# A change to a kernel

A Trainium2 kernel in raw Bass. Each change is traced through the code before it is run; then its result is given, and at the end why.

## The inputs

From the reference program:

~~~python
kernel_name = 'mk_conv_seq_d2_conv_nhwc256_r2_12be40'
~~~

The reference program's inputs, by name, type and shape:

~~~text
x: float32 [16, 32, 32, 128]
L0_conv_w_perc: float32 [384, 1, 3, 3]
L0_conv_b_perc: float32 [384]
L0_conv_w_up1: float32 [256, 384, 1, 1]
L0_conv_b_up1: float32 [256]
L0_conv_w_up2: float32 [128, 256, 1, 1]
L0_conv_b_up2: float32 [128]
L0_conv_w_qkv: float32 [384, 128]
L0_conv_b_qkv: float32 [384]
L1_conv_gamma: float32 [128]
L1_conv_beta: float32 [128]
L1_conv_Wq: float32 [128, 128]
L1_conv_bq: float32 [128]
L1_conv_Wk: float32 [128, 128]
L1_conv_bk: float32 [128]
L1_conv_Wv: float32 [128, 128]
L1_conv_bv: float32 [128]
L1_conv_Wp: float32 [128, 128]
L1_conv_bp: float32 [128]
~~~

## The kernel

This version passes the check below. Parts that the changes do not touch are left out, as marked.

~~~python
from contextlib import ExitStack
import concourse.bass as bass
from concourse import mybir
F32 = mybir.dt.float32
F32R = mybir.dt.float32r
ALU = mybir.AluOpType
ACT = mybir.ActivationFunctionType
AX = mybir.AxisListType
B, H, W, C = 16, 32, 32, 128
PIX = H * W
TILES = PIX // 128
HALF = PIX // 2
# ... lines 13 to 18 left out
WIN = 6 * WP
# ... lines 20 to 25 left out
CONST_W = 128 + WIN + 128
class Count:
    def __init__(self, handle, per_image, unit=1):
        self.handle, self.per_image, self.unit = handle, per_image, unit
    def after(self, n, e):
        value = n * (self.per_image * self.unit) + (e + 1) * self.unit
        return self.handle, max(value, 0) if isinstance(value, int) else value
# ... lines 33 to 79 left out
def is_last(n):
    return isinstance(n, int) and n == B - 1
# ... lines 82 to 87 left out
    before = USES[:USES.index((user, x, m, bank))]
# ... lines 89 to 93 left out
def conv_seq_kernel(nc, ins, out):
    ctx = ExitStack()
    with ctx:
# ... lines 97 to 107 left out
        ident, mask, group_avg = const[:, 0:128], const[:, 128:128 + WIN], const[:, 128 + WIN:CONST_W]
# ... lines 109 to 112 left out
        gamma, beta, bq1, bk1, bv1 = (cols[:, 9 + k:10 + k] for k in range(5))
# ... lines 114 to 136 left out
        v_tok = sb("v_tok", [128, TILES, 128])
        zeros = sb("zeros", [128, 256 - 2 * W], mybir.dt.bfloat16)
        nm0 = sb("nm0", [128, TILES])
        sum0 = sb("sum0", [128, TILES])
        rec0 = sb("rec0", [128, TILES])
# ... lines 142 to 144 left out
        pt = sb("pt", [128, 2 * W + TILES * WINDOW])
# ... lines 146 to 149 left out
        moments = sb("moments", [128, 2])
        g_mom = sb("g_mom", [128, 2])
        gn = sb("gn", [128, 5])
        neg_var, var_eps, rstd, gn_a, gn_nb = (gn[:, k:k + 1] for k in range(5))
# ... lines 154 to 158 left out
        vv_at = region("vv_mem", 2 * TILES * 128)
        vv_t = placed("vv_t", [128, TILES, 128], vv_at)
        nm1 = sb("nm1", [128, TILES])
        sum1 = sb("sum1", [128, TILES])
        rec1 = sb("rec1", [128, TILES])
        e = [sb(f"e_{k}", [128, PIX]) for k in range(2)]
        e_by_keys = [sb(f"e_by_keys_{k}", [128, PIX]) for k in range(2)]
        et_at = region("et_mem", 2 * TILES * HALF)
        et = placed("et", [128, TILES, PIX], et_at)
        wc_f = placed("wc_f", [128, NT, 3, D], et_at)
        w_up1_t = placed("w_up1_t", [128, 3, D], et_at + 4 * NT * 3 * D)[:, :, :]
        diag = placed("diag", [128, 2, 3, 3, 128], et_at + 4 * (NT + 1) * 3 * D)
        xp_one = placed("xp_one", [128, HP, WP], et_at)
        u_one = placed("u_one", [128, 2, QUADS, 4, W], et_at + 4 * (NT + 1) * 3 * D)
        d2_one = placed("d2_one", [128, 4, QUADS, W], vv_at)
        d4_one = placed("d4_one", [128, 2, QUADS, W], vv_at + 4 * 4 * QUADS * W)
        r_tok = sb("r_tok", [128, 4, 128])
        a_all = sb("a_all", [128, HALF])
        bp_row = sb("bp_row", [128, 128])
        ps_s = ctx.enter_context(nc.psum_tensor("ps_s", [128, PIX], F32))
        ps_t = ctx.enter_context(nc.psum_tensor("ps_t", [128, PIX], F32))
        work_all = ctx.enter_context(nc.psum_tensor("work", [128, 4 * HALF], F32))
        work = [work_all[:, k * HALF:(k + 1) * HALF] for k in range(4)]
        def bank(user, idx, n):
            return work[bank_number(user, idx, n)]
        def score_tile(n, t):
            return (ps_s, ps_t)[t % 2]
        x_loaded = count("x_loaded", 4, 16)
# ... lines 187 to 193 stand in the diff
        t_hi_ready, t_lo_ready = count("t_hi_ready", 3), count("t_lo_ready", 3)
        taken, u_step = count("taken", 2), count("u_step", 10)
        g_ready, g_hi_ready, g_lo_ready = count("g_ready", 4), count("g_hi_ready", 4), count("g_lo_ready", 4)
        h_ready, h_hi_ready, h_lo_ready = count("h_ready", 2), count("h_hi_ready", 2), count("h_lo_ready", 2)
        q_ready, k_ready, v_ready = count("q_ready", 2), count("k_ready", 2), count("v_ready", 2)
        max0_ready, p0_ready, rec0_ready, p0n_ready = (
            count("max0_ready", 4), count("p0_ready", 4), count("rec0_ready", 4), count("p0n_ready", 4))
        pt_ready, halo_turned = count("pt_ready", 4), count("halo_turned", 4)
        y_ready, stat_ready = count("y_ready", 2), count("stat_ready", 2)
        gn_step = count("gn_step", 7)
        rstd_ready = count("rstd_ready", 1)
        xn_ready, xn_hi_ready, xn_lo_ready = (
            count("xn_ready", 2), count("xn_hi_ready", 2), count("xn_lo_ready", 2))
        qq_hi_ready, qq_lo_ready = count("qq_hi_ready", 2), count("qq_lo_ready", 2)
        kk_hi_ready, kk_lo_ready = count("kk_hi_ready", 2), count("kk_lo_ready", 2)
        vv_ready, r_tok_ready = count("vv_ready", 2), count("r_tok_ready", 2)
        max1_ready, e_ready, et_ready = count("max1_ready", 8), count("e_ready", 8), count("et_ready", 8)
        written, moved = ([count(f"{name}_{k}", 4, 16) for k in range(2)] for name in ("written", "moved"))
        a_ready, rec1_ready, o_ready = count("a_ready", 4), count("rec1_ready", 2), count("o_ready", 2)
        ident_loaded, taps_loaded, cols_loaded, up1_loaded, const_loaded, loads = (
            count(name, 1, 16) for name in ("ident_loaded", "taps_loaded", "cols_loaded", "up1_loaded", "const_loaded", "loads"))
        unit_ready = count("unit_ready", 4)
        diag_ready, fold_ready = count("diag_ready", 2), count("fold_ready", 2)
        bv_spread = count("bv_spread", 1)
        first_ready, chunk_ready, wc_hi_ready, wc_lo_ready = (
            count("first_ready", 3), count("chunk_ready", 3), count("wc_hi_ready", NT), count("wc_lo_ready", NT))
        made, zeroed, cleared, scaled = count("made", 1), count("zeroed", 1), count("cleared", 1), count("scaled", 1)
        w2_hi_ready, w2_ready, w0_hi_ready, w0_ready = (
            count("w2_hi_ready", 1), count("w2_ready", 1), count("w0_hi_ready", 1), count("w0_ready", 1))
        w1_hi_ready, w1_ready, vp_ready, biases_ready = (
            count("w1_hi_ready", 1), count("w1_ready", 1), count("vp_ready", 1), count("biases_ready", 1))
        FREED_BY = dict(conv=u_step, up2=h_ready, q=q_ready, k=k_ready, v=v_ready,
                        at=pt_ready, av=y_ready, gn=gn_step, qq=qq_lo_ready, kk=kk_lo_ready,
                        vv=vv_ready, pv=a_ready, pj=o_ready)
        FREED_BY["as"] = max0_ready
        def bank_free(user, idx, n):
            return read_by(*previous_user(user, idx, n))
        def read_by(u, x, n):
            if x >= 0 and u == "gn":
                x = 2
# ... lines 234 to 239 stand in the diff
            return xp_one if is_one(n) else xp
        def u_of(n):
            return u_one if is_one(n) else u
        def d2_of(n):
            return d2_one if is_one(n) else d2
        def d4_of(n):
            return d4_one if is_one(n) else d4
        def inside(padded, half):
            return padded[:, 1 + half * ROWS:1 + (half + 1) * ROWS, 1:1 + W]
        def own_at(u):
            return 2 * W + u * WINDOW
        def own_windows(x, j):
            at = own_at(2 * j)
            return x[:, at:at + 2 * WINDOW].rearrange("p (g c) -> p g c", c=WINDOW)[:, :, 0:128]
        def left_blocks(x, j):
            at = own_at(2 * j + 1) - W
            return x[0:W, at - 160:at - 160 + 2 * WINDOW].rearrange("p (g c) -> p g c", c=WINDOW)[:, :, 160:WINDOW]
        def right_blocks(x, j):
            at = 2 * j * WINDOW
            return x[96:128, at:at + 2 * WINDOW].rearrange("p (g c) -> p g c", c=WINDOW)[:, :, 0:W]
        x_view = ins["x"].rearrange("b r w c -> w b r c")
        out_view = out.rearrange("b (t r) w c -> (r w) (b t) c", r=4)
# ... lines 262 to 279 left out
        def _(sp):
# ... lines 281 to 296 left out
            def store(n, k):
                sp.wait_ge(*o_ready.after(n, k))
                sp.dma_start(out_view[:, bass.ds(n * TILES + 4 * k, 4), :], r_tok[:, :, :]).then_inc(stored.handle, 16)
# ... lines 300 to 303 left out
            def move_out(n, t):
                sp.wait_ge(*e_ready.after(n, t))
                sp.dma_start(e_blocks[t % 4].rearrange("(a q m) -> q a m", a=4, q=128),
                             e[t % 2][:, :].rearrange("q (a m) -> q a m", a=4)).then_inc(written[t % 2].handle, 16)
            def move_in(n, t):
                sp.wait_ge(*written[t % 2].after(n, t // 2))
                sp.dma_start(e_by_keys[t % 2][:, :], e_blocks[t % 4].rearrange("(p c) -> p c", p=128)) \
                  .then_inc(moved[t % 2].handle, 16)
# ... lines 312 to 354 left out
            def drain_program():
# ... lines 356 to 377 left out
                move_out(B - 2, 3)
                move_in(B - 2, 2)
                move_out(B - 2, 4)
                store(B - 3, 1)
                move_in(B - 2, 3)
                move_out(B - 2, 5)
                move_in(B - 2, 4)
                move_out(B - 2, 6)
                move_in(B - 2, 5)
                move_out(B - 2, 7)
                move_in(B - 2, 6)
                move_in(B - 2, 7)
                move_out(B - 1, 0)
                move_out(B - 1, 1)
                move_in(B - 1, 0)
                store(B - 2, 0)
                move_out(B - 1, 2)
                move_in(B - 1, 1)
                move_out(B - 1, 3)
                move_in(B - 1, 2)
                move_out(B - 1, 4)
                move_in(B - 1, 3)
# ... lines 400 to 411 stand in the diff
        @block.tensor
        def _(te):
            def mm3(dst, w_pair, x_pair, first=True, last=True):
                (wh, wl), (xh, xl) = w_pair, x_pair
                te.matmul(dst, wh, xl, start=first, stop=False)
                te.matmul(dst, wl, xh, start=False, stop=False)
                return te.matmul(dst, wh, xh, start=False, stop=last)
            def conv(n, k):
                te.wait_ge(*t_lo_ready.after(n, k // 2))
                te.wait_ge(*bank_free("conv", k, n))
                if is_first(n):
                    te.wait_ge(*wc_lo_ready.after(0, k))
                for m in range(2):
                    dst = bank("conv", k, n)[:, m * 256:(m + 1) * 256]
                    for dx in range(3):
                        xs = [t[:, k, dx:dx + W, :].rearrange("p w q -> p (w q)") for t in (t_hi_mem, t_lo_mem)]
                        ws = [wc[:, k, dx, m * 128:(m + 1) * 128] for wc in (wc_hi, wc_lo)]
                        mm = mm3(dst, ws, xs, dx == 0, dx == 2)
                mm.then_inc(pe["conv"].handle, 1)
            def up2(n, half):
                te.wait_ge(*g_lo_ready.after(n, 2 * half + 1))
                te.wait_ge(*bank_free("up2", half, n))
                if is_first(n):
                    te.wait_ge(*w2_ready.after(0, 0))
                for m in range(2):
                    mm = mm3(bank("up2", half, n)[:, :], (w2_hi[:, m, :], w2_lo[:, m, :]),
                             (g_hi[:, m, :], g_lo[:, m, :]), m == 0, m == 1)
                mm.then_inc(pe["up2"].handle, 1)
# ... lines 440 to 455 left out
            def v(n, half):
# ... lines 457 to 460 left out
                for t in range(4):
                    at = half * HALF + t * 128
                    mm = te.matmul(bank("v", half, n)[:, t * 128:(t + 1) * 128], h[:, at:at + 128], w_v[:, :],
                                   start=True, stop=True)
                mm.then_inc(pe["v"].handle, 1)
            def local_scores(n, j):
# ... lines 467 to 471 left out
                for u in range(2):
                    t = 2 * j + u
                    dst = bank("as", j, n)[:, u * WIN:(u + 1) * WIN]
                    mm = te.matmul(dst, q_all[:, t * 128:(t + 1) * 128], kp[:, 4 * t:4 * t + 6, :].rearrange("p r w -> p (r w)"),
                                   start=True, stop=True)
                mm.then_inc(pe["as"].handle, 1)
            def local_probs_t(n, j):
                te.wait_ge(*p0n_ready.after(n, j))
                te.wait_ge(*bank_free("at", j, n))
                for u in range(2):
                    mm = te.transpose(bank("at", j, n)[:, u * 128:(u + 1) * 128], pn[:, u, W:W + 128], ident)
                mm.then_inc(pe["at"].handle, 1)
# ... lines 484 to 501 left out
            def group_moments(n):
                te.wait_ge(*gn_step.after(n, 1))
# ... lines 504 to 506 left out
                te.matmul(bank("gn", 0, n)[:, 0:2], group_avg, moments[:, :], start=True, stop=True) \
# ... lines 508 to 512 left out
            def vv(n, half):
                te.wait_ge(*xn_ready.after(n, half))
                te.wait_ge(*bank_free("vv", half, n))
                for t in range(4):
                    pix = slice((4 * half + t) * 128, (4 * half + t + 1) * 128)
                    mm = te.transpose(bank("vv", half, n)[:, t * 128:(t + 1) * 128], y[:, pix], ident)
                mm.then_inc(pe["vv"].handle, 1)
            def output_projection(n, half):
                te.wait_ge(*a_ready.after(n, 2 * half + 1))
                te.wait_ge(*bank_free("pj", half, n))
                if is_first(n):
                    te.wait_ge(*vp_ready.after(0, 0))
                for t in range(4):
                    mm = te.matmul(bank("pj", half, n)[:, t * 128:(t + 1) * 128], a_all[:, t * 128:(t + 1) * 128], w_vp[:, :],
                                   start=True, stop=True)
                mm.then_inc(pe["pj"].handle, 1)
            def scores(n, t):
                te.wait_ge(*qq_lo_ready.after(n, t // 4))
                if is_first(n) and t == 0:
                    te.wait_ge(*vp_ready.after(0, 0))
                    te.wait_ge(*biases_ready.after(0, 0))
                te.wait_ge(*kk_lo_ready.after(n, 1))
                te.wait_ge(*e_ready.after(n, t - 2))
                for half in range(2):
                    keys = slice(half * HALF, (half + 1) * HALF)
# ... lines 538 to 543 stand in the diff
                te.wait_ge(*vv_ready.after(n, 1))
                te.wait_ge(*bank_free("pv", j, n))
                for kt in range(TILES):
                    mm = te.matmul(bank("pv", j, n)[:, 0:256], vv_t[:, kt, :], et[:, kt, pixels_],
                                   start=kt == 0, stop=kt == TILES - 1)
                mm.then_inc(pe["pv"].handle, 1)
            def fold(k):
                te.wait_ge(*up1_loaded.after(0, 0))
                te.wait_ge(*diag_ready.after(0, k))
                for dx in range(3):
                    for j in range(3):
                        mm = te.matmul(folded[k][:, dx, :], diag[:, k, j, dx, :], w_up1_t[:, j, :],
                                       start=(j == 0), stop=(j == 2))
                mm.then_inc(fold_ready.handle, 1)
            def make_weights():
                te.wait_ge(*cols_loaded.after(0, 0))
                te.wait_ge(*unit_ready.after(0, 3))
                te.wait_ge(loads.handle, 16 * N_LOADS)
                te.matmul(ps_s[:, 0:128], wv_t, wl1[:, 3, :], start=True, stop=True)
                te.wait_ge(*bv_spread.after(0, 0))
                te.matmul(ps_s[:, 128:256], bv_wide, wl1[:, 3, :], start=True, stop=True)
                for m in range(2):
                    for j in range(3):
                        mm = te.matmul(ps_s[:, 256 + m:257 + m], w_up1_t[:, j, m * 128:(m + 1) * 128],
                                       b_perc[:, j:j + 1], start=(j == 0), stop=(j == 2))
                mm.then_inc(made.handle, 1)
# ... lines 570 to 711 left out
            def drain_program():
# ... lines 713 to 770 left out
                local_probs_t(B - 1, 3)
                scores(B - 2, 6)
                local_values(B - 1, 1)
                values(B - 2, 0)
                group_moments(B - 1)
                values(B - 2, 1)
                scores(B - 2, 7)
                qq(B - 1, 0)
                kk(B - 1, 0)
                kk(B - 1, 1)
                output_projection(B - 2, 0)
                qq(B - 1, 1)
                scores(B - 1, 0)
                scores(B - 1, 1)
                scores(B - 1, 2)
                values(B - 2, 2)
                scores(B - 1, 3)
                scores(B - 1, 4)
                values(B - 2, 3)
                output_projection(B - 2, 1)
                scores(B - 1, 5)
                scores(B - 1, 6)
                vv(B - 1, 0)
# ... lines 794 to 799 stand in the diff
                values(B - 1, 3)
                output_projection(B - 1, 1)
            run(te, fill_program, turn_program, drain_program)
        @block.scalar
        def _(act):
            def t_hi_part(n, k):
                two = slice(2 * k, 2 * k + 2)
                act.wait_ge(*(t_ready.after(n, k - 1) if k else t_one_ready.after(n, 0)))
                act.wait_ge(*pe["conv"].after(n - 1, 2 * k + 1))
                act.activation(t_hi_mem[:, two, 1:1 + W, :], t_f_mem[:, two, 1:1 + W, :], ACT.Copy).then_inc(t_hi_ready.handle, 1)
            def take(n, k, row):
                act.wait_ge(*pe["conv"].after(n, k))
                if is_one(n):
                    act.wait_ge(*fold_ready.after(0, 1))
                else:
                    act.wait_ge(*g_lo_ready.after(n - 1, 3))
                act.activation(u_of(n)[:, :, :, row, :], bank("conv", k, n)[:, :]
                               .rearrange("p (m w r) -> p m r w", m=2, r=QUADS), ACT.Copy).then_inc(taken.handle, 1)
            def u_half(n, k):
                return u_of(n)[:, k % 2, (k // 2) * 4:(k // 2) * 4 + 4].rearrange("p g r w -> p (g r w)")
            def gelu(n, k):
                m = k % 2
                act.wait_ge(*u_step.after(n, 9))
                if is_first(n):
                    act.wait_ge(*biases_ready.after(0, 0))
                act.activation(u_half(n, k), u_half(n, k), ACT.Gelu, bias=b_hid[:, m:m + 1]).then_inc(g_ready.handle, 1)
            def g_hi_part(n, k):
                act.wait_ge(*g_ready.after(n, k))
                act.wait_ge(*pe["up2"].after(n, k // 2 - 1))
                act.activation(g_hi[:, k % 2, :], u_half(n, k), ACT.Copy).then_inc(g_hi_ready.handle, 1)
            def h_hi_half(n, k):
# ... lines 831 to 834 left out
                act.activation(h_hi[:, :], h[:, cols_], ACT.Copy).then_inc(h_hi_ready.handle, 1)
            def q_half(n, k):
# ... lines 837 to 840 left out
                act.activation(q_all[:, k * HALF:(k + 1) * HALF], bank("q", k, n)[:, :], ACT.Identity, bias=bq0_s) \
                   .then_inc(q_ready.handle, 1)
            def k_half(n, k):
# ... lines 844 to 847 left out
                act.activation(inside(kp, k), bank("k", k, n)[:, :].rearrange("p (r w) -> p r w", r=ROWS),
                               ACT.Identity, bias=b_qkv[:, 1:2]).then_inc(k_ready.handle, 1)
            def local_exp(n, j):
                act.wait_ge(*max0_ready.after(n, j))
                for u in range(2):
                    t, tile = 2 * j + u, p0[:, 2 * (j % 2) + u]
                    ins_ = act.activation(tile, tile, ACT.Exp, bias=nm0[:, t:t + 1], scale=-1.0, accum_out=sum0[:, t:t + 1])
                ins_.then_inc(p0_ready.handle, 1)
            def local_scale(n, j):
# ... lines 857 to 859 left out
                for u in range(2):
                    t = 2 * j + u
                    ins_ = act.activation(pn[:, u, :].rearrange("p (r w) -> p r w", r=6), p0[:, 2 * (j % 2) + u, :, 1:1 + W],
                                          ACT.Copy, scale=rec0[:, t:t + 1])
                ins_.then_inc(p0n_ready.handle, 1)
            def pt_pair(n, j):
# ... lines 866 to 869 left out
                act.activation(own_windows(pt, j), bank("at", j, n)[:, 0:256].rearrange("p (u c) -> p u c", u=2), ACT.Copy) \
                   .then_inc(pt_ready.handle, 1)
            def xn_hi_half(n, k):
                cols_ = slice(k * HALF, (k + 1) * HALF)
                act.wait_ge(*xn_ready.after(n, k))
                act.wait_ge(*pe["qq"].after(n - 1, 1))
                act.wait_ge(*pe["kk"].after(n - 1, 1))
                act.activation(xn_hi[:, cols_], y[:, cols_], ACT.Copy).then_inc(xn_hi_ready.handle, 1)
            def qq_hi_half(n, k):
                act.wait_ge(*pe["qq"].after(n, k))
                act.wait_ge(*pe["s"].after(n - 1, 7))
                act.activation(qq_hi[:, k * HALF:(k + 1) * HALF], bank("qq", k, n)[:, :], ACT.Identity, bias=bq1_s) \
                   .then_inc(qq_hi_ready.handle, 1)
            def kk_hi_half(n, k):
                act.wait_ge(*pe["kk"].after(n, k))
                act.wait_ge(*pe["s"].after(n - 1, 7))
                act.activation(kk_hi[:, k * HALF:(k + 1) * HALF], bank("kk", k, n)[:, :], ACT.Identity, bias=bk1) \
                   .then_inc(kk_hi_ready.handle, 1)
            def vv_half(n, k):
                act.wait_ge(*pe["vv"].after(n, k))
                act.wait_ge(*r_tok_ready.after(n - 1, k))
                act.wait_ge(*pe["pv"].after(n - 1, 3))
                act.activation(vv_t[:, 4 * k:4 * k + 4, :], bank("vv", k, n)[:, :].rearrange("p (t c) -> p t c", t=4),
                               ACT.Copy).then_inc(vv_ready.handle, 1)
# ... lines 894 to 905 stand in the diff
                pixels_ = a_all[:, (j % 2) * 256:(j % 2 + 1) * 256].rearrange("p (t i q) -> p t q i", t=2, q=4)
                act.activation(pixels_, bank("pv", j, n)[:, 0:256].rearrange("p (t q i) -> p t q i", t=2, q=4), ACT.Copy) \
                   .then_inc(a_ready.handle, 1)
            def scale_biases():
                act.wait_ge(*cols_loaded.after(0, 0))
                act.activation(bq0_s, b_qkv[:, 0:1], ACT.Copy, scale=SCALE)
                act.activation(bq1_s, bq1, ACT.Copy, scale=SCALE).then_inc(scaled.handle, 1)
            def row_2_first():
                act.wait_ge(*up1_loaded.after(0, 0))
                act.wait_ge(*taps_loaded.after(0, 0))
                for dx in range(3):
                    act.activation(tap_row_2[:, dx, :], w_up1_t[:, 0, :], ACT.Copy,
                                   scale=wperc[:, 0, 2, dx:dx + 1]).then_inc(first_ready.handle, 1)
            def wc_hi_unit(k):
                if k < 4:
                    act.wait_ge(*unit_ready.after(0, k))
                elif k == 4:
                    act.wait_ge(*fold_ready.after(0, 0))
                else:
                    act.wait_ge(*chunk_ready.after(0, 2))
                act.activation(wc_hi[:, k], units[k], ACT.Copy, scale=WINO_SCALE[k]).then_inc(wc_hi_ready.handle, 1)
            def w2_hi_part():
                act.wait_ge(loads.handle, 16 * N_LOADS)
                act.activation(w2_hi[:, :, :], w_up2, ACT.Copy) \
                   .then_inc(w2_hi_ready.handle, 1)
            def w0_hi_part():
                act.wait_ge(loads.handle, 16 * N_LOADS)
                act.activation(w0_hi[:, 0, :], w_qk[:, 0, :], ACT.Copy, scale=SCALE)
                act.activation(w0_hi[:, 1, :], w_qk[:, 1, :], ACT.Copy) \
                   .then_inc(w0_hi_ready.handle, 1)
            def w1_hi_part():
                act.wait_ge(loads.handle, 16 * N_LOADS)
                act.activation(w1_hi[:, 0, :], wl1[:, 0, :], ACT.Copy, scale=SCALE)
                act.activation(w1_hi[:, 1, :], wl1[:, 1, :], ACT.Copy).then_inc(w1_hi_ready.handle, 1)
            def w_vp_part():
                act.wait_ge(*made.after(0, 0))
                act.activation(w_vp[:, :], ps_s[:, 0:128], ACT.Copy).then_inc(vp_ready.handle, 1)
# ... lines 943 to 1127 left out
            def drain_program():
# ... lines 1129 to 1190 left out
                vv_half(B - 2, 1)
                pt_pair(B - 1, 3)
                exp(B - 2, 5)
                exp(B - 2, 6)
                a_part(B - 2, 0)
                xn_hi_half(B - 1, 0)
                xn_hi_half(B - 1, 1)
                a_part(B - 2, 1)
                qq_hi_half(B - 1, 0)
                kk_hi_half(B - 1, 0)
                kk_hi_half(B - 1, 1)
                exp(B - 2, 7)
                qq_hi_half(B - 1, 1)
                exp(B - 1, 0)
                exp(B - 1, 1)
                exp(B - 1, 2)
                a_part(B - 2, 2)
                exp(B - 1, 3)
                a_part(B - 2, 3)
                exp(B - 1, 4)
                vv_half(B - 1, 0)
                exp(B - 1, 5)
# ... lines 1213 to 1218 stand in the diff
                a_part(B - 1, 3)
            run(act, fill_program, turn_program, drain_program)
        @block.gpsimd
        def _(pool):
            def minus(dst, full, hi):
                return pool.tensor_tensor(dst, full, hi, ALU.subtract)
            def differences(n):
                pool.wait_ge(*xp_ready.after(n, 1))
                for r in (1, 2, 0, 3):
                    ins_ = pool.tensor_tensor(d2_of(n)[:, r], xp_of(n)[:, r + 2:r + 31:4, 1:1 + W],
                                              xp_of(n)[:, r:r + 29:4, 1:1 + W], ALU.subtract)
                    if r in (2, 3):
                        ins_.then_inc(d_ready.handle, 1)
            def transform(n):
                pool.wait_ge(*t_mid_ready.after(n, 0))
                pool.wait_ge(*pe["conv"].after(n - 1, 1))
                low, high = (d4_of(n)[:, k] for k in range(2))
                pool.tensor_tensor(t_f[:, 0, :, 1:1 + W], high, low, ALU.add)
                pool.tensor_tensor(t_f[:, 1, :, 1:1 + W], high, low, ALU.subtract).then_inc(t_one_ready.handle, 1)
            def t_lo_part(n, k):
                two = slice(2 * k, 2 * k + 2)
                pool.wait_ge(*t_hi_ready.after(n, k))
# ... lines 1241 to 1251 left out
            def inverse_deviation(n):
                pool.wait_ge(*gn_step.after(n, 4))
                pool.tensor_tensor(rstd, var_eps, minus_half[:, :], ALU.pow).then_inc(rstd_ready.handle, 1)
# ... lines 1255 to 1258 left out
            def residual(n, k):
# ... lines 1260 to 1266 left out
                pool.tensor_tensor(r_tok[:, :, :], vv_t[:, four, :], bp_row[:, :].rearrange("p (a c) -> p a c", a=1)
                                   .broadcast_to([128, 4, 128]), ALU.add).then_inc(r_tok_ready.handle, 1)
# ... lines 1269 to 1367 left out
        def _(dve):
# ... lines 1369 to 1377 left out
            def transform_even(n):
                dve.wait_ge(*xp_ready.after(n, 1))
                x, d = xp_of(n), d4_of(n)
                dve.scalar_tensor_tensor(d[:, 0], x[:, 1:30:4, 1:1 + W], -4.0, x[:, 3:32:4, 1:1 + W], ALU.mult, ALU.add)
                dve.scalar_tensor_tensor(d[:, 1], x[:, 2:31:4, 1:1 + W], -4.0, x[:, 4:33:4, 1:1 + W], ALU.mult, ALU.add) \
                   .then_inc(t_mid_ready.handle, 1)
            def transform_two(n):
# ... lines 1385 to 1387 left out
                for k, two in ((2, 2.0), (3, -2.0)):
                    ins_ = dve.scalar_tensor_tensor(t_f[:, k, :, 1:1 + W], d[:, 1], two, d[:, 2], ALU.mult, ALU.add)
                ins_.then_inc(t_ready.handle, 1)
            def transform_ends(n):
# ... lines 1392 to 1394 left out
                for k in range(2):
                    ins_ = dve.scalar_tensor_tensor(t_f[:, 4 + k, :, 1:1 + W], d[:, k], -4.0, d[:, 2 + k],
                                                    ALU.mult, ALU.add)
# ... lines 1398 to 1404 left out
            def diagonal(k):
# ... lines 1406 to 1408 left out
                dve.tensor_tensor(diag[:, k], ident.rearrange("p (a b c) -> p a b c", a=1, b=1).broadcast_to([128, 3, 3, 128]),
                                  taps, ALU.mult).then_inc(diag_ready.handle, 1)
            def row_2_rest():
                for dx in range(3):
                    acc = tap_row_2[:, dx, :]
                    dve.wait_ge(*first_ready.after(0, dx))
                    step(dve.scalar_tensor_tensor(acc, w_up1_t[:, 1, :], wperc[:, 1, 2, dx:dx + 1], acc,
                                                  ALU.mult, ALU.add))
                    dve.scalar_tensor_tensor(acc, w_up1_t[:, 2, :], wperc[:, 2, 2, dx:dx + 1], acc,
                                             ALU.mult, ALU.add).then_inc(chunk_ready.handle, 1)
            def near_units():
                dve.wait_ge(*fold_ready.after(0, 0))
                dve.wait_ge(*chunk_ready.after(0, 2))
                step(dve.tensor_tensor(units[0], folded[0], tap_row_2, ALU.add))
                dve.wait_ge(*fold_ready.after(0, 1))
                step(dve.tensor_tensor(units[1], units[0], folded[1], ALU.subtract))
                dve.tensor_tensor(units[0], units[0], folded[1], ALU.add).then_inc(unit_ready.handle, 2)
            def far_units():
                dve.wait_ge(*chunk_ready.after(0, 2))
                step(dve.scalar_tensor_tensor(units[2], tap_row_2, 4.0, folded[0], ALU.mult, ALU.add))
                dve.wait_ge(*fold_ready.after(0, 1))
                step(dve.scalar_tensor_tensor(units[3], folded[1], -2.0, units[2], ALU.mult, ALU.add))
                dve.scalar_tensor_tensor(units[2], folded[1], 2.0, units[2], ALU.mult, ALU.add).then_inc(unit_ready.handle, 2)
            def wc_lo_unit(k):
                dve.wait_ge(*wc_hi_ready.after(0, k))
                dve.scalar_tensor_tensor(wc_lo[:, k], units[k], WINO_SCALE[k], wc_hi[:, k].bitcast(F32),
                                         ALU.mult, ALU.subtract) \
                   .then_inc(wc_lo_ready.handle, 1)
            def w2_lo_part():
                dve.wait_ge(*w2_hi_ready.after(0, 0))
                dve.tensor_tensor(w2_lo[:, :, :], w_up2,
                                  w2_hi[:, :, :].bitcast(F32), ALU.subtract).then_inc(w2_ready.handle, 1)
            def w0_lo_part():
                dve.wait_ge(*w0_hi_ready.after(0, 0))
                dve.scalar_tensor_tensor(w0_lo[:, 0, :], w_qk[:, 0, :], SCALE, w0_hi[:, 0, :].bitcast(F32),
                                         ALU.mult, ALU.subtract)
                dve.tensor_tensor(w0_lo[:, 1, :], w_qk[:, 1, :], w0_hi[:, 1, :].bitcast(F32), ALU.subtract).then_inc(w0_ready.handle, 1)
            def w1_lo_part():
                dve.wait_ge(*w1_hi_ready.after(0, 0))
                dve.scalar_tensor_tensor(w1_lo[:, 0, :], wl1[:, 0, :], SCALE, w1_hi[:, 0, :].bitcast(F32),
                                         ALU.mult, ALU.subtract)
                dve.tensor_tensor(w1_lo[:, 1, :], wl1[:, 1, :], w1_hi[:, 1, :].bitcast(F32), ALU.subtract) \
# ... lines 1451 to 1454 left out
            def biases():
                dve.wait_ge(*vp_ready.after(0, 0))
                dve.tensor_tensor(bp_row[:, :], ps_s[:, 128:256], bp_row[:, :], ALU.add)
                dve.tensor_tensor(b_hid, ps_s[:, 256:258], b_up1, ALU.add).then_inc(biases_ready.handle, 1)
            def product(n, k):
                return bank("conv", k, n)[:, :].rearrange("p (m w r) -> p m r w", m=2, r=QUADS)
            def sum_and_difference(n, k, sum_row, difference_row):
# ... lines 1462 to 1465 left out
                dve.tensor_tensor(u[:, :, :, sum_row, :], row, product(n, k), ALU.add).then_inc(u_step.handle, 1)
                dve.tensor_tensor(row, row, product(n, k), ALU.subtract).then_inc(u_step.handle, 1)
            def combine(n, row, factor, other, last):
                u = u_of(n)
                dve.wait_ge(*u_step.after(n, last))
                dve.scalar_tensor_tensor(u[:, :, :, row, :], u[:, :, :, other, :], factor, u[:, :, :, row, :],
                                         ALU.mult, ALU.add).then_inc(u_step.handle, 1)
            def combine_own(n, row, factor, other, last):
                u = u_of(n)
                dve.wait_ge(*u_step.after(n, last))
                dve.scalar_tensor_tensor(u[:, :, :, row, :], u[:, :, :, row, :], factor, u[:, :, :, other, :],
                                         ALU.mult, ALU.add).then_inc(u_step.handle, 1)
            def end_row(n, k, row, last):
# ... lines 1479 to 1481 left out
                dve.tensor_tensor(u[:, :, :, row, :], u[:, :, :, row, :], product(n, k), ALU.add) \
                   .then_inc(u_step.handle, 1)
            def h_half(n, k):
# ... lines 1485 to 1488 left out
                dve.scalar_tensor_tensor(h[:, cols_].rearrange("p (r w) -> p r w", r=ROWS),
                                         bank("up2", k, n)[:, :].rearrange("p (r w) -> p r w", r=ROWS), b_up2,
                                         inside(xp_of(n), k), ALU.add, ALU.add) \
                   .then_inc(h_ready.handle, 1)
            def biased_lo(dst, src, bias, hi):
                return dve.scalar_tensor_tensor(dst, src, bias, hi, ALU.add, ALU.subtract)
            def v_half(n, k):
                dve.wait_ge(*pe["v"].after(n, k))
                dve.wait_ge(*pe["av"].after(n - 1, 1))
                dve.tensor_tensor(v_tok[:, 4 * k:4 * k + 4, :], bank("v", k, n)[:, :].rearrange("p (t c) -> p t c", t=4),
                                  bv0_row[:, :].rearrange("p (a c) -> p a c", a=1).broadcast_to([128, 4, 128]),
                                  ALU.add).then_inc(v_ready.handle, 1)
            def local_mask_max(n, j):
# ... lines 1502 to 1510 left out
                for u in range(2):
                    t = 2 * j + u
                    ins_ = dve.tensor_tensor_reduce(p0[:, 2 * (j % 2) + u].rearrange("p r w -> p (r w)"),
                                                    bank("as", j, n)[:, u * WIN:(u + 1) * WIN], mask, -1.0, -MASKED,
                                                    ALU.add, ALU.min, nm0[:, t:t + 1])
                ins_.then_inc(max0_ready.handle, 1)
            def local_rec(n, j):
                dve.wait_ge(*p0_ready.after(n, j))
                dve.reciprocal(rec0[:, 2 * j:2 * j + 2], sum0[:, 2 * j:2 * j + 2]).then_inc(rec0_ready.handle, 1)
            def halo_turn(n, j):
                dve.wait_ge(*p0n_ready.after(n, j))
                dve.wait_ge(*pe["av"].after(n - 1, j // 2))
                if is_first(n):
                    dve.wait_ge(*cleared.after(0, 0))
                dve.transpose(left_blocks(pt, j), pn[96:128, :, W + 128:WINDOW])
                dve.transpose(right_blocks(pt, j), pn[0:W, :, 0:W]).then_inc(halo_turned.handle, 1)
            def y_half(n, k):
                cols_ = slice(k * HALF, (k + 1) * HALF)
                dve.wait_ge(*pe["av"].after(n, k))
                dve.wait_ge(*pe["vv"].after(n - 1, k))
                dve.wait_ge(*xn_lo_ready.after(n - 1, k))
                dve.tensor_tensor(y[:, cols_], bank("av", k, n)[:, :], h[:, cols_], ALU.add) \
                   .then_inc(y_ready.handle, 1)
                dve.wait_ge(*y_ready.after(n, k))
                dve.bn_stats(stats[:, k, :], y[:, cols_]).then_inc(stat_ready.handle, 1)
            def channel_moments(n):
                dve.wait_ge(*stat_ready.after(n, 1))
# ... lines 1538 to 1558 stand in the diff
                    cols_ = slice(k * HALF, (k + 1) * HALF)
                    dve.tensor_scalar(y[:, cols_], y[:, cols_], gn_a, gn_nb, ALU.mult, ALU.subtract) \
                       .then_inc(xn_ready.handle, 1)
            def qq_lo_half(n, k):
                cols_ = slice(k * HALF, (k + 1) * HALF)
                dve.wait_ge(*qq_hi_ready.after(n, k))
                biased_lo(qq_lo[:, cols_], bank("qq", k, n)[:, :], bq1_s, qq_hi[:, cols_].bitcast(F32)) \
                    .then_inc(qq_lo_ready.handle, 1)
            def kk_lo_half(n, k):
                cols_ = slice(k * HALF, (k + 1) * HALF)
                dve.wait_ge(*kk_hi_ready.after(n, k))
                biased_lo(kk_lo[:, cols_], bank("kk", k, n)[:, :], bk1, kk_hi[:, cols_].bitcast(F32)) \
                    .then_inc(kk_lo_ready.handle, 1)
            def row_max(n, t):
                dve.wait_ge(*pe["s"].after(n, t))
                dve.wait_ge(*e_ready.after(n - 1, t))
                dve.tensor_reduce(nm1[:, t:t + 1], score_tile(n, t)[:, :], AX.X, ALU.max, negate=True) \
                   .then_inc(max1_ready.handle, 1)
            def et_turn(n, t):
                dve.wait_ge(*moved[t % 2].after(n, t // 2))
                if is_first(n) and t == 0:
                    dve.wait_ge(*g_lo_ready.after(1, 3))
                    dve.wait_ge(*h_ready.after(1, 1))
                dve.wait_ge(*pe["pv"].after(n - 1, t // 2))
                dve.transpose(et[:, :, t * 128:(t + 1) * 128].rearrange("p b (q j) -> p q b j", q=4),
                              e_by_keys[t % 2][:, :].rearrange("p (q b j) -> p q b j", q=4, b=TILES)) \
                   .then_inc(et_ready.handle, 1)
            def output(n, k):
                four = slice(4 * k, 4 * k + 4)
                dve.wait_ge(*e_ready.after(n, 4 * k + 3))
                dve.reciprocal(rec1[:, four], sum1[:, four]).then_inc(rec1_ready.handle, 1)
# ... lines 1590 to 1592 left out
                for t in range(4):
                    ins_ = dve.scalar_tensor_tensor(r_tok[:, t, :], bank("pj", k, n)[:, t * 128:(t + 1) * 128],
                                                    rec1[:, 4 * k + t:4 * k + t + 1], r_tok[:, t, :],
                                                    ALU.mult, ALU.add)
# ... lines 1597 to 1789 left out
            def drain_program():
# ... lines 1791 to 1868 left out
                et_turn(B - 2, 4)
                row_max(B - 2, 7)
                et_turn(B - 2, 5)
                kk_lo_half(B - 1, 0)
                kk_lo_half(B - 1, 1)
                qq_lo_half(B - 1, 0)
                output(B - 2, 0)
                row_max(B - 1, 0)
                qq_lo_half(B - 1, 1)
                row_max(B - 1, 1)
                et_turn(B - 2, 6)
                row_max(B - 1, 2)
                et_turn(B - 2, 7)
                row_max(B - 1, 3)
                et_turn(B - 1, 0)
                row_max(B - 1, 4)
                et_turn(B - 1, 1)
                output(B - 2, 1)
                row_max(B - 1, 5)
                et_turn(B - 1, 2)
                row_max(B - 1, 6)
                et_turn(B - 1, 3)
                row_max(B - 1, 7)
# ... lines 1892 to 1899 stand in the diff
        "L1_conv_Wq", "L1_conv_Wk", "L1_conv_Wv", "L1_conv_Wp", "L1_conv_bp"]
_COLS = [("L0_conv_b_perc", 3), ("L0_conv_b_up1", 2), ("L0_conv_b_up2", 1), ("L0_conv_b_qkv", 3), ("L1_conv_gamma", 1),
         ("L1_conv_beta", 1), ("L1_conv_bq", 1), ("L1_conv_bk", 1), ("L1_conv_bv", 1)]
def kernel(**inputs):
    import numpy as np
    import concourse.bacc as bacc
    from concourse.bass_utils import run_bass_kernel_spmd
    const = np.zeros((128, CONST_W), np.float32)
    const[:, 0:128] = np.eye(128)
    row, col = np.arange(128) // W, np.arange(128) % W
    key_row, key_col = np.arange(WIN) // WP, np.arange(WIN) % WP
    dy, dx = key_row[None] - row[:, None], key_col[None] - col[:, None]
    const[:, 128:128 + WIN] = np.where((dy >= 0) & (dy <= 2) & (dx >= 0) & (dx <= 2), 0.0, MASKED)
    groups = np.arange(128) // GROUP
    const[:, 128 + WIN:] = (groups[:, None] == groups[None]) / GROUP
    nc = bacc.Bacc("TRN2", target_bir_lowering=False, num_devices=1)
    arrays, views = {}, {}
    cols = [np.asarray(inputs[name]).reshape(128, k) if name == "L0_conv_b_perc"
            else np.asarray(inputs[name]).reshape(k, 128).T for name, k in _COLS]
    extra = {"const": const, "cols": np.ascontiguousarray(np.concatenate(cols, axis=1))}
    extra["L0_conv_w_up1"] = np.ascontiguousarray(np.asarray(inputs["L0_conv_w_up1"]).reshape(2 * C, C, 3).transpose(1, 2, 0))
    extra["L0_conv_w_up2"] = np.ascontiguousarray(np.asarray(inputs["L0_conv_w_up2"]).reshape(C, 2 * C).T)
    extra["L0_conv_w_qkv"] = np.ascontiguousarray(np.asarray(inputs["L0_conv_w_qkv"]).T)
# ... lines 1923 to 1931 left out
~~~

## The check

Each version is built for the chip and then run in the instruction-level simulator with its race detector on. The run must end, and the outputs must be finite and agree with the reference within bounds. A version can fail by a data race, a semaphore race, a deadlock, NaN or inf, wrong values, a read of memory that it has not written, or a refusal by the build. The simulator fills memory that was never written with NaN and refuses most reads of bytes that still belong to an earlier tile.

## Change 1, to the kernel above

~~~diff
--- before.py
+++ after.py
@@ -187,7 +187,7 @@
         stored = count("stored", 2, 16)
         pe = {u: count(f"pe_{u}", k) for u, k in dict(
             conv=6, up2=2, q=2, k=2, v=2, av=2, at=4, gn=1, qq=2, kk=2, vv=2, pv=4, pj=2,
-            s=8).items()}
+            s=8, t=2).items()}
         pe["as"] = count("pe_as", 4)
         xp_ready, t_one_ready, t_ready = count("xp_ready", 2), count("t_one_ready", 1), count("t_ready", 2)
         d_ready, t_mid_ready = count("d_ready", 2), count("t_mid_ready", 1)
@@ -234,6 +234,8 @@
             if x >= 0 and u == "conv":
                 return taken.after(n, x // 2) if x in (0, 2) else u_step.after(n, (1, 3, 8, 9)[(1, 3, 4, 5).index(x)])
             return FREED_BY[u].after(n, x)
+        def by_pe(n, t):
+            return is_last(n) and t >= TILES - 2
         def is_one(n):
             return isinstance(n, int) and n == 1
         def xp_of(n):
@@ -400,12 +402,8 @@
                 store(B - 2, 1)
                 move_out(B - 1, 5)
                 move_in(B - 1, 4)
-                move_out(B - 1, 6)
                 move_in(B - 1, 5)
-                move_out(B - 1, 7)
-                move_in(B - 1, 6)
                 store(B - 1, 0)
-                move_in(B - 1, 7)
                 store(B - 1, 1)
             run(sp, fill_program, turn_program, drain_program)
             sp.wait_ge(*stored.after(B - 1, 1))
@@ -538,6 +536,11 @@
                     mm = mm3(score_tile(n, t)[:, keys], [x[:, t * 128:(t + 1) * 128] for x in (qq_hi, qq_lo)],
                              [x[:, keys] for x in (kk_hi, kk_lo)])
                 mm.then_inc(pe["s"].handle, 1)
+            def probs_t(n, t):
+                te.wait_ge(*e_ready.after(n, t))
+                for kt in range(TILES):
+                    mm = te.transpose(score_tile(n, t)[:, kt * 128:(kt + 1) * 128], e[t % 2][:, kt * 128:(kt + 1) * 128], ident)
+                mm.then_inc(pe["t"].handle, 1)
             def values(n, j):
                 pixels_ = slice(j * 256, (j + 1) * 256)
                 te.wait_ge(*et_ready.after(n, 2 * j + 1))
@@ -794,6 +797,8 @@
                 vv(B - 1, 1)
                 values(B - 1, 0)
                 scores(B - 1, 7)
+                probs_t(B - 1, 6)
+                probs_t(B - 1, 7)
                 values(B - 1, 1)
                 output_projection(B - 1, 0)
                 values(B - 1, 2)
@@ -894,12 +899,22 @@
             def exp(n, t):
                 act.wait_ge(*max1_ready.after(n, t))
                 act.wait_ge(*written[t % 2].after(n, t // 2 - 1))
-                act.wait_ge(*et_ready.after(n, t - 3 if t < TILES - 1 else t - 2))
+                act.wait_ge(*et_ready.after(n, t - 2 if t == TILES - 1 or by_pe(n, t + 1) else t - 3))
                 if t % 4 == 0:
                     act.wait_ge(*rec1_ready.after(n - 1, t // 4))
+                if by_pe(n, t):
+                    act.activation(e[t % 2][:, :], score_tile(n, t)[:, :], ACT.Exp, bias=nm1[:, t:t + 1],
+                                   accum_out=sum1[:, t:t + 1]).then_inc(e_ready.handle, 1)
+                    return
                 act.activation(e[t % 2][:, :].rearrange("p (a b i) -> p b a i", a=4, b=TILES),
                                score_tile(n, t)[:, :].rearrange("p (b a i) -> p b a i", a=4, b=TILES), ACT.Exp,
                                bias=nm1[:, t:t + 1], accum_out=sum1[:, t:t + 1]).then_inc(e_ready.handle, 1)
+            def et_copy(n, t):
+                act.wait_ge(pe["t"].handle, t - 5)
+                act.wait_ge(*et_ready.after(n, t - 1))
+                act.activation(et[:, :, t * 128:(t + 1) * 128].rearrange("p b (q j) -> p b q j", q=4),
+                               score_tile(n, t)[:, :].rearrange("p (b j q) -> p b q j", b=TILES, q=4), ACT.Copy) \
+                   .then_inc(et_ready.handle, 1)
             def a_part(n, j):
                 act.wait_ge(*pe["pv"].after(n, j))
                 act.wait_ge(*pe["pj"].after(n, j // 2 - 1))
@@ -1213,6 +1228,8 @@
                 vv_half(B - 1, 1)
                 exp(B - 1, 6)
                 exp(B - 1, 7)
+                et_copy(B - 1, 6)
+                et_copy(B - 1, 7)
                 a_part(B - 1, 0)
                 a_part(B - 1, 1)
                 a_part(B - 1, 2)
@@ -1538,21 +1555,21 @@
                 dve.memset(stat_mark[:, :], 0.0)
                 dve.bn_aggr(moments[:, :], stats[:, :, :].rearrange("p a s -> p (a s)")).then_inc(gn_step.handle, 1)
                 dve.wait_ge(*gn_step.after(n, 0))
-                dve.scalar_tensor_tensor(moments[:, 1:2], moments[:, 0:1], moments[:, 0:1], moments[:, 1:2],
-                                         ALU.mult, ALU.add).then_inc(gn_step.handle, 1)
+                dve.tensor_scalar(moments[:, 1:2], moments[:, 0:1], moments[:, 0:1], moments[:, 1:2],
+                                  ALU.mult, ALU.add).then_inc(gn_step.handle, 1)
             def group_variance(n):
                 dve.wait_ge(*pe["gn"].after(n, 0))
                 dve.tensor_copy(g_mom[:, :], bank("gn", 0, n)[:, 0:2]).then_inc(gn_step.handle, 1)
                 dve.wait_ge(*gn_step.after(n, 2))
-                dve.scalar_tensor_tensor(neg_var, g_mom[:, 0:1], g_mom[:, 0:1], g_mom[:, 1:2],
-                                         ALU.mult, ALU.subtract).then_inc(gn_step.handle, 1)
+                dve.tensor_scalar(neg_var, g_mom[:, 0:1], g_mom[:, 0:1], g_mom[:, 1:2],
+                                  ALU.mult, ALU.subtract).then_inc(gn_step.handle, 1)
                 dve.wait_ge(*gn_step.after(n, 3))
                 dve.tensor_scalar(var_eps, neg_var, -1.0, EPS, ALU.mult, ALU.add).then_inc(gn_step.handle, 1)
             def group_norm(n):
                 dve.wait_ge(*rstd_ready.after(n, 0))
-                dve.tensor_tensor(gn_a, gamma, rstd, ALU.mult).then_inc(gn_step.handle, 1)
+                dve.tensor_scalar(gn_a, gamma, rstd, 1.0, ALU.mult, ALU.mult).then_inc(gn_step.handle, 1)
                 dve.wait_ge(*gn_step.after(n, 5))
-                dve.scalar_tensor_tensor(gn_nb, g_mom[:, 0:1], gn_a, beta, ALU.mult, ALU.subtract) \
+                dve.tensor_scalar(gn_nb, g_mom[:, 0:1], gn_a, beta, ALU.mult, ALU.subtract) \
                    .then_inc(gn_step.handle, 1)
                 dve.wait_ge(*gn_step.after(n, 6))
                 for k in range(2):
@@ -1892,8 +1909,6 @@
                 et_turn(B - 1, 4)
                 et_turn(B - 1, 5)
                 output(B - 1, 0)
-                et_turn(B - 1, 6)
-                et_turn(B - 1, 7)
                 output(B - 1, 1)
             run(dve, fill_program, turn_program, drain_program)
 _INS = ["x", "L0_conv_w_perc", "L0_conv_w_up1", "L0_conv_w_up2", "L0_conv_w_qkv", "L0_conv_b_qkv",
~~~

### Trace

1. The hunks in diff order.
- `pe` gains `t=2`, one more semaphore, `pe_t`.
- `by_pe(n, t)` is true only for image 15 with t >= 6.
- SP drain: `move_out` 6, 7 and `move_in` 6, 7 of image 15 go. They touch `e`, `e_blocks`, `e_by_keys`, `written` and `moved`.
- PE: `probs_t` transposes `e[t % 2]` into `ps_s` or `ps_t`. Two calls follow `scores(B - 1, 7)`.
- ACT `exp`: the `et_ready` index changes, and a plain-layout branch is added.
- ACT `et_copy`: score tile to `et`, increments `et_ready`. Two calls follow `exp(B - 1, 7)`.
- DVE: four group-norm operations become `tensor_scalar`.
- DVE drain: `et_turn` 6 and 7 go.

2. New semaphore. `pe["t"]` is incremented once per `probs_t`, so it reaches 1 and then 2. `et_copy` waits for `t - 5`, which is 1 for t=6 and 2 for t=7. No other image increments it, so the raw values match.

3. `by_pe` inside loops. For a symbolic n, `is_last` is False. The index is then `t - 2` for t=7 and `t - 3` otherwise, as before. For n=0 or 1 the same holds. For n=15 the exps wait on: t=4 -> index 1, t=5 -> 3, t=6 -> 4, t=7 -> 5.

4. Removed SP blocks. `move_out(15, 6)` carried `e_ready(15, 6)`, and `move_in(15, 5)` sat behind it. `move_in(5)` overwrites `e_by_keys[1]`, last read by `et_turn(3)`. Is that read still ordered first? `move_out(5)` waits for `e_ready(15, 5)`, and `exp(15, 5)` now waits for `et_ready(15, 3)`, value 124. `move_in(5)` follows on SP, so the read is over. `move_in(4)` needs `et_turn(2)`, which the same wait covers. `e_blocks[1]`, rewritten by `move_out(5)`, was read by `move_in(1)`, finished before `et_turn(1)`.

5. Could the stronger exp waits form a cycle?
- `exp(5)` needs `et_turn(3)`, which on DVE follows `row_max(6)`. That needs `scores(6)`, which needs `e_ready(4)`. `et_turn(3)` needs `move_in(3)`, issued after `move_out(4)`, again `e_ready(4)`. `exp(4)` is earlier on ACT.
- `exp(6)` needs `et_turn(4)`, after `row_max(7)`, after `scores(7)`, which needs `e_ready(5)`. Ahead of it on PE are `vv(15, 1)` and `values(15, 0)`; the latter needs `vv_ready(15, 1)`, and `vv_half(15, 1)` precedes `exp(6)` on ACT. Bank waits: the table is left out, but `vv(15, 1)` already had to finish before `exp(6)` through that `vv_half`, and `values(15, 0)` already had to run before `scores(7)`, hence before `exp(7)` and every `a_part` of this image. Only a release by `exp(6)` itself could matter, and no entry of `FREED_BY` is `e_ready`.
- `et_turn(4)` needs `move_in(4)`, behind `move_out(5)`: `e_ready(5)`.
- `exp(7)` needs `et_turn(5)`, which needs `move_in(5)` and `written[1]` of tile 5. Nothing there waits for tile 6. No cycle.

6. PE tail. `probs_t(6)` needs `e_ready(6)`, `probs_t(7)` needs `e_ready(7)`; neither exp waits on anything behind them on PE. ACT then runs `et_copy(6)`, `et_copy(7)`, `a_part(0)`, and `values(0)` was issued earlier. `values(1)` needs `et_ready` 124, which DVE supplies. `output_projection(15, 0)` needs `a_part(1)`, which needs `values(1)`. `values(3)` needs 128, supplied by `et_copy(7)`. DVE's `output(0)` no longer stands before any turn that PE needs. The tail drains.

7. Score banks. `probs_t(6)` writes `ps_s`; `exp(6)`, its last reader, signalled `e_ready(6)`, and `row_max(6)` finished before `exp(6)` through `max1_ready`. `probs_t(7)` writes `ps_t` after `e_ready(7)`. While it runs, `et_copy(6)` reads `ps_s`, in other banks. `et_copy(7)` waits for count 2. Each 128-column output stays in one bank, four per bank; the Trainium skill's PSUM page says packed transposes that do not accumulate are safe with clearing flags.

8. `e` buffers. `exp(6)` overwrites `e[0]` after `written[0].after(15, 2)`, which is `move_out(4)`; `exp(7)` overwrites `e[1]` after `move_out(5)`. Both transfers remain. Nothing overwrites either buffer after `probs_t`.

9. Writing `et`. The removed `et_turn` 6, 7 carried `pe["pv"].after(n - 1, 3)` and `moved`. Can `et_copy` overwrite columns that `values(14, 3)` still reads? ACT has earlier run `a_part(B - 2, 3)`, which waits for `pe["pv"].after(14, 3)`, and `vv_half(15, 0)` waits for the same value. That wait closes it on ACT's own queue. The older DVE writes of these columns are behind `et_ready` 126.

10. `et_ready` with two producers. DVE takes it to 126. `et_copy(6)` waits for `after(15, 5)` = 126 and raises it to 127; `et_copy(7)` waits for 127 and raises it to 128. No ACT increment can substitute for a DVE one, and 128 is what `values(3)` expects.

11. Layout. The DMA path maps query 4J+Q to partition a*32+J, column Q*256+b*32+i. The 32x32 turn then puts key b*128+a*32+i on partition a*32+i, at `et[:, b, t*128 + Q*32 + J]`. In the new path, transposing block kt of plain `e` gives partition = key within kt, column kt*128 + query. `et_copy` reads `(b j q)` with q=4, column b*128+4J+Q, and writes `(q j)`, column Q*32+J. Both agree, and `a_part`'s reordering stays right. Shapes are [128, 8, 4, 32] on each side, three free dims, like the old exp.

12. Operands. PE reads SBUF and writes fp32 PSUM; ACT reads PSUM and writes SBUF. The allocator defaults are left out; `y` and `pn` are transposed with `ident` in the same form, although the dtype of `e` is not printed.

13. Group norm. `tensor_scalar` computes (in op0 s1) op1 s2. The moments give mean*mean + var; `neg_var` gives mean*mean - second; `gn_nb` gives mean*gn_a - beta; `gn_a` gives gamma*rstd*1.0. All equal the old formulas. Pointer scalars may be read early, and the Trainium skill's vector page warns that a same-engine result used as a scalar is stale without a semaphore. Here `gn_step.after(n, 0)`, `(n, 2)`, `(n, 5)` and `rstd_ready` stand before the respective reads. Two pointer scalars must share a dtype; the pairs are columns of `moments`, of `g_mom`, and `gn_a` with `beta`, apparently all fp32. Each operation still gives one increment, seven in total.

14. Weighing. No race, cycle or index fault appears. The riskiest new access is `et_copy` writing `et` without its own `pv` wait, closed by `act.wait_ge(*pe["pv"].after(n, j))` in `a_part(B - 2, 3)`. Next is `move_in(15, 5)`, closed by the changed `exp(5)` wait. What remains is the unprinted dtype of `e` and the bank table. The forecast is a pass.

Verdict before the run: it passes the check (chance of passing: 88 in 100).

### Result

The version passed the check.

## Why change 1 passed

A near version failed with a data race:

~~~text
RaceCondition: Single-core race (core 0)
WRITE(e_by_keys_1) without proper synchronization with prior op READ(e_by_keys_1) which is DVE instruction #1581, but this WRITE is only synchronized with DVE instructions through #1579. The current op is SDMA packets on HWDGE queue of SP (qSPDynamicHW) engines 0,1,2,3,4,5,6,7,8,9,10,11,12,13,14,15 (#354 on engine 0).
Prior Instruction I-5893 : DVE StreamTranspose wait:S[pe_pv]>=58 out=[dt.float32@et_61_set+384:[[8192, 128], [32, 4], [1024, 8], [1, 32]]] in=[dt.float32@e_by_keys_1_set:[[1024, 128], [1, 1024]]]  update:S[et_ready]++1
[cut]
~~~

From that version to this one:

~~~diff
--- before.py
+++ after.py
@@ -900,5 +900,5 @@
                 act.wait_ge(*max1_ready.after(n, t))
                 act.wait_ge(*written[t % 2].after(n, t // 2 - 1))
-                act.wait_ge(*et_ready.after(n, t - 3 if t < TILES - 1 else t - 2))
+                act.wait_ge(*et_ready.after(n, t - 2 if t == TILES - 1 or by_pe(n, t + 1) else t - 3))
                 if t % 4 == 0:
                     act.wait_ge(*rec1_ready.after(n - 1, t // 4))
~~~

The easiest place to break is `move_in(B - 1, 5)`, a DMA that rewrites `e_by_keys[1]` while `et_turn(B - 1, 3)` may still read it. `move_in` waits only on `written`, so its safety comes indirectly. Before the change, `move_out(B - 1, 6)` stood ahead of it on SP and waited for `e_ready(15, 6)`. `exp(15, 6)` in turn waited for `et_ready(15, 3)`, value 15*8 + 4 = 124. The change deletes that `move_out`.

What remains is `move_out(B - 1, 5)`, which waits for `exp(15, 5)`. The near version's `t - 3 if t < TILES - 1 else t - 2` makes that exp wait only for `et_ready(15, 2)`, 123. Its run reported the race on `e_by_keys_1`. The prior read writes `et` at +384 = 3*128 and waits for `pe_pv` >= 58 = 14*4 + 2, which is `et_turn(15, 3)`. The writing DMA is likely `move_in(15, 5)`. The gap from #1579 to #1581 fits `et_turn(2)`, `row_max(6)`, `et_turn(3)`.

Here `by_pe(n, t + 1)` is true at n=15, t=5, so the exp waits for 124 and the read ends first. The deciding rule, shown by the message and the code, is that a DMA overwrite needs a wait chain covering the buffer's last read when another compute engine made that read. No chip run is shown.

The trace in hindsight. The forecast was right. Step 4 decided it: it asked whether the read by `et_turn(3)` still precedes `move_in(5)` once `move_out(6)` is gone, and closed it with the changed wait at 124. Step 3's indices 1, 3, 4, 5 recount correctly. Step 14 ranks `et_copy` above `move_in(15, 5)` as the riskiest access, although the near run broke at the latter; it still names the right closing line. Step 5 leaned on the left-out bank table and step 12 on the left-out dtype of `e`. The pass settles both for the simulator only; the chip is not run.

To carry over. When a DMA is removed from a queue, list the waits it carried for the DMAs issued behind it, and recount whether the remaining chain still covers the last read of each buffer they overwrite.
